# A change to a kernel

A Trainium2 kernel in raw Bass. Each change is traced through the code before it is run; then its result is given, and at the end why.

## The inputs

From the reference program:

~~~python
kernel_name = 'mk_flamingo_gated_d2_seqx_r4_f7f04f'
~~~

The reference program's inputs, by name, type and shape:

~~~text
x: float32 [1, 2048, 256]
ctx_1024: float32 [1, 1601, 256]
mask_BxS2_bf1: bool [1, 1601]
g_xattn: float32 [2]
g_ffn: float32 [2]
L0_xattn_gm: float32 [256]
L0_xattn_bm: float32 [256]
L0_xattn_gl: float32 [256]
L0_xattn_bl: float32 [256]
L0_xattn_Wq: float32 [256, 1024]
L0_xattn_Wk: float32 [256, 1024]
L0_xattn_Wv: float32 [256, 1024]
L0_xattn_Wo: float32 [1024, 256]
L0_ffn_W1: float32 [1024, 256]
L0_ffn_b1: float32 [1024]
L0_ffn_W2: float32 [256, 1024]
L0_ffn_b2: float32 [256]
L0_ffn_scale: float32 []
L1_xattn_Wq: float32 [256, 256]
L1_xattn_bq: float32 [256]
L1_xattn_Wk: float32 [256, 256]
L1_xattn_bk: float32 [256]
L1_xattn_Wv: float32 [256, 256]
L1_xattn_bv: float32 [256]
L1_xattn_Wo: float32 [256, 256]
L1_xattn_bo: float32 [256]
L1_ffn_wqkv: float32 [2, 256, 1536]
L1_ffn_q_scale: float32 [2, 64]
L1_ffn_k_scale: float32 [2, 64]
L1_ffn_wo: float32 [2, 512, 256]
L1_ffn_ln_g: float32 [2, 256]
L1_ffn_ln_b: float32 [2, 256]
L1_ffn_w1: float32 [2, 256, 1364]
L1_ffn_b1: float32 [2, 1364]
L1_ffn_w2: float32 [2, 682, 256]
L1_ffn_b2: float32 [2, 256]
~~~

## The kernel

This version passes the check below. Parts that the changes do not touch are left out, as marked.

~~~python
import numpy as np
import concourse.bass as bass
from concourse import mybir
from contextlib import ExitStack
fp32 = mybir.dt.float32
fp16 = mybir.dt.float16
bf16 = mybir.dt.bfloat16
int32 = mybir.dt.int32
ALU = mybir.AluOpType
ACT = mybir.ActivationFunctionType
AX = mybir.AxisListType
P = 128
S, D = 2048, 256
CTX = 1601
ST = S // P
CT = -(-CTX // P)
CLAST = CTX - (CT - 1) * P
DK = D // P
EPS = 1e-5
BANK = 512
# ... lines 21 to 34 left out
    return engine.scalar_tensor_tensor(out=lo, in0=x, scalar=FF_SCALE, in1=hi, op0=ALU.mult, op1=ALU.subtract)
# ... lines 36 to 51 left out
class Memory:
    def __init__(self, nc, ctx):
        self.nc, self.ctx, self.sems, self.free = nc, ctx, {}, []
        self.X = self.sbuf("X", [P, ST, D])
        self.ident = self.sbuf("ident", [P, P])
        self.gate = self.sbuf("gate", [P, 4])
        self.mean = self.sbuf("mean", [P, ST])
        self.rstd = self.sbuf("rstd", [P, ST])
        self.PS = ctx.enter_context(nc.psum_tensor("PS", [P, 8, BANK], fp32))
    def sbuf(self, name, shape, dtype=fp32):
        return self.ctx.enter_context(self.nc.sbuf_tensor(name, shape, dtype))
    def sem(self, name):
        self.sems[name] = self.free.pop() if self.free else self.ctx.enter_context(self.nc.semaphore(name))
        return self.sems[name]
    def give_back(self, prefix, sp):
        ended = [self.sems.pop(name) for name in list(self.sems) if name.startswith(prefix)]
        for sem in ended:
            sp.sem_clear(sem)
        self.free += ended
def token_statistics(nc, m, name, src, T, twice=False, sems=None, loads=None):
    sems = sems or name
    with ExitStack() as own:
        sb = lambda n, s, d=fp32: own.enter_context(nc.sbuf_tensor(f"{name}_{n}", s, d))
        stats = sb("stats", [P, T, 6])
        work = sb("work", [P, 8, T])
        mean, rstd = m.mean[:, 0:T], m.rstd[:, 0:T]
        stats_done, step = m.sem(f"{sems}_stats"), m.sem(f"{sems}_step")
        root_wanted, root_done = m.sem(f"{sems}_rootw"), m.sem(f"{sems}_root")
# ... lines 80 to 82 left out
                def _(sp):
                    loads(sp)
# ... lines 85 to 92 left out
                def chain(ins):
                    done[0] += 1
                    ins.then_inc(step, 1)
                    dve.wait_ge(step, done[0])
# ... lines 97 to 120 left out
            def _(act):
                nc.scalar.preload_act_table(ACT.Sqrt)
                for i in range(2 if twice else 1):
                    act.wait_ge(root_wanted, i + 1)
                    nc.scalar.activation(work[:, 7, :], work[:, 6, :], ACT.Sqrt).then_inc(root_done, 1)
def layernorm_transposed(nc, m, name, src, dst, dst0, groups, affine=None, twice=False, sems=None, loads=None):
# ... lines 127 to 129 left out
        staged = [own.enter_context(nc.sbuf_tensor(f"{name}_staged{i}", [P, 4, D], fp32)) for i in range(2)]
        normed, transposed, moved = m.sem(f"{sems}_normed"), m.sem(f"{sems}_tr"), m.sem(f"{sems}_mv")
# ... lines 132 to 166 left out
        for s, (c0, n) in enumerate(spans):
# ... lines 168 to 179 left out
        last = nc.vector.tensor_copy(r, m.PS[a:a + 1, 0:4, :].rearrange("p b c -> p (b c)"))
    last.then_inc(reduced, 1)
def context_attention(nc, m, x_d, ident_d, gates_d, ctx_d, mask_d, valid_d, aux_k_d, aux_q_d, affines_d, wq_d, wk_d, wv_d, wo_d):
    with ExitStack() as own:
        sb = lambda n, s, d=fp32: own.enter_context(nc.sbuf_tensor(f"a_{n}", s, d))
# ... lines 185 to 190 left out
        K_hi, K_lo = ([sb(f"K_{part}{e}", [P, KEYS], fp16) for e in range(2)] for part in ("hi", "lo"))
        Q_hi, Q_lo = ([sb(f"Q_{part}{e}", [P, S], fp16) for e in range(2)] for part in ("hi", "lo"))
        V = [sb(f"V{e}", [P, KT, P]) for e in range(2)]
        probs = [sb(f"probs{i}", [P, 2 * BANK]) for i in range(4)]
        prob_sums = [sb(f"prob_sums{i}", [P, 2 * BANK]) for i in range(2)]
        ones = sb("ones", [P, AD])
        wqkv = [sb(f"w{n}", [P, DK, P]) for n in "qkv"]
        w_hi, w_lo = ([sb(f"w{n}_{part}", [P, DK, P], fp16) for n in "qkv"] for part in ("hi", "lo"))
        W_SCALE = 64.0
        wo = sb("wo", [P, D])
# ... lines 201 to 206 left out
        squares = [[sb(f"squares{j}{i}", [P, BANK], bf16) for i in range(4)] for j in range(2)]
        head_ones = sb("head_ones", [P, 32], bf16)
        peaks, top, bound = sb("peaks", [P, 3]), sb("top", [1, 3]), sb("bound", [1, 1])
# ... lines 210 to 212 left out
        stats = [sb(f"stats{i}", [P, n, 6]) for i, n in enumerate((CT, ST))]
        work = [sb(f"work{i}", [P, 8, n]) for i, n in enumerate((CT, ST))]
        means = [(sb("ctx_mean", [P, CT]), sb("ctx_rstd", [P, CT])), (m.mean, m.rstd)]
        ctx_tile = lambda t: probs[t // 4][:, t % 4 * D:(t % 4 + 1) * D]
        staged = prob_sums
        NKU, NQU, NVU = -(-KEYS // BANK), S // BANK, -(-KT // 4)
        UNITS, NORMS = NKU + NQU + NVU, NKU + NQU
        CHUNKS = S // BANK
        STEPS = CHUNKS * KT
        MIXES = ST // 2
        SCALE = AD ** -0.5
# ... lines 224 to 249 left out
        projected, split_hi, unit_free = (m.sem(f"a_{n}") for n in ("projected", "hi", "unit_free"))
# ... lines 251 to 258 left out
        squared, normed, peaked, peaks_turned, topped, bounded = (
            m.sem(f"a_{n}") for n in ("squared", "normed", "peaked", "peaks_turned", "topped", "bounded"))
# ... lines 261 to 266 left out
        stats_done, ln_step, root_wanted, root_done = (m.sem(f"a_{n}") for n in ("stats", "ln_step", "root_wanted", "root_done"))
        ln_staged, ln_turned, ln_moved, ln_split = (m.sem(f"a_{n}") for n in ("ln_staged", "ln_turned", "ln_moved", "ln_split"))
        GROUPS = [(0, range(4 * g, min(4 * g + 4, CT)), 4 * g * P) for g in range(-(-CT // 4))]
# ... lines 270 to 284 left out
        with nc.Block() as block:
# ... lines 286 to 658 left out
            def _(dve):
                steps = [0]
                def chain(ins):
                    steps[0] += 1
                    ins.then_inc(ln_step, 1)
                    dve.wait_ge(ln_step, steps[0])
                def statistics(kind, tiles):
                    for t in tiles:
                        x = m.X[:, t, :] if kind else ctx_tile(t)
                        nc.vector.bn_stats(stats[kind][:, t, :], x).then_inc(stats_done, 1)
# ... lines 669 to 912 left out
                    for j in (2 * half_chunk, 2 * half_chunk + 1):
                        invert(PAIRS - 1, CHUNKS - 1, j)
                    scale_half(half_chunk)
                for u, bank in enumerate(LAST_MIX_BANKS):
# ... lines 917 to 923 stand in the diff
        sb = lambda n, s, d=fp32: own.enter_context(nc.sbuf_tensor(f"b_{n}", s, d))
        W1T, W2T = sb("W1T", [P, DK, H]), sb("W2T", [P, HT, D])
        b1, b2, scale = sb("b1", [P, HT]), sb("b2", [P, 2, D]), sb("scale", [P, 1])
        stats, work = sb("stats", [P, ST, 6]), sb("work", [P, 8, ST])
        staged = [sb(f"staged{i}", [P, 4, D]) for i in range(2)]
# ... lines 929 to 932 left out
        hidden_hi, hidden_lo = ([sb(f"hidden_{part}{i}", [P, HT, BANK], fp16) for i in range(2)] for part in ("hi", "lo"))
        W1_hi, W2_hi, yT_hi = sb("W1_hi", [P, DK, H], fp16), sb("W2_hi", [P, HT, D], fp16), sb("yT_hi", [P, DK, S], fp16)
        W1_lo, W2_lo, yT_lo = sb("W1_lo", [P, DK, H], fp16), sb("W2_lo", [P, HT, D], fp16), sb("yT_lo", [P, DK, S], fp16)
        out_b = [sb(f"out{i}", [P, BANK]) for i in range(2)]
        w1_in, w2_in, scaled = (m.sem(f"b_{n}") for n in ("w1_in", "w2_in", "scaled"))
        loaded, first_done, pairs_in = m.sem("b_loaded"), m.sem("b_first"), m.sem("b_pairs")
        stats_done, ln_step, root_wanted, root_done = (m.sem(f"b_{n}") for n in ("stats", "ln_step", "root_wanted", "root_done"))
        staged_done, turned, moved = (m.sem(f"b_{n}") for n in ("staged", "turned", "moved"))
        blocked, outer, updated = (m.sem(f"b_{n}") for n in ("blocked", "outer", "updated"))
        up, acted, down, biased, added = (m.sem(f"b_{n}") for n in ("up", "acted", "down", "biased", "added"))
# ... lines 943 to 945 left out
        with nc.Block() as block:
            @block.sync
            def _(sp):
                sp.dma_start(W1T[:], w1_d).then_inc(w1_in, 16)
                sp.dma_start(W2T[:], w2_d).then_inc(w2_in, 16)
                sp.dma_start(b1[:], b1_d).then_inc(loaded, 16)
                sp.dma_start(b2[:], b2_d.partition_broadcast(P)).then_inc(loaded, 16)
# ... lines 953 to 958 stand in the diff
                pool.wait_ge(w_hi, 1)
                for t in range(HT):
                    cols = slice(t * P, (t + 1) * P)
                    take_lo(nc.gpsimd, W1_lo[:, :, cols], W1T[:, :, cols], W1_hi[:, :, cols]).then_inc(w_split, 1)
                pool.wait_ge(w_hi, 2)
                take_lo(nc.gpsimd, W2_lo[:], W2T[:], W2_hi[:]).then_inc(w_split, 1)
            @block.tensor
            def _(pe):
                def turn_group(g):
                    pe.wait_ge(staged_done, g + 1)
                    if g >= 2:
                        pe.wait_ge(moved, g - 1)
                    for k in range(DK):
                        for j in range(4):
                            last = nc.tensor.transpose(m.PS[:, LN_BANK + 2 * (g % 2) + k, j * P:(j + 1) * P],
                                                       staged[g % 2][:, j, k * P:(k + 1) * P], m.ident[:])
# ... lines 975 to 990 left out
                def raise_tiles(c, tiles):
                    pe.wait_ge(y_split, c + 1)
                    for t in tiles:
                        pe.wait_ge(w_split, t + 1)
                        if c * HT + t >= 4:
                            pe.wait_ge(acted, c * HT + (t - 3))
# ... lines 997 to 1055 left out
                def chain(ins):
                    steps[0] += 1
                    ins.then_inc(ln_step, 1)
                    dve.wait_ge(ln_step, steps[0])
# ... lines 1060 to 1161 left out
CH_HEADS, CH_D = 16, 16
GROUP = 4
LH, LD = 8, 64
INNER = LH * LD
# ... lines 1166 to 1168 left out
    def __init__(self, nc, m, sources):
        self.nc, self.sources = nc, sources
        self.hi, self.lo = m.sbuf("qkv_hi", [P, DK, 3 * INNER], fp16), m.sbuf("qkv_lo", [P, DK, 3 * INNER], fp16)
        self.s = {n: m.sem(f"d_{n}") for n in self.SIGNALS}
    def load(self, sp, raw, l):
        sp.dma_start(raw[:], self.sources[l]).then_inc(self.s["w_in"], 16)
# ... lines 1175 to 1177 left out
        for k, cols in self.PIECES:
            x = raw[:, k, cols]
            nc.gpsimd.tensor_scalar(x, x, FF_SCALE, None, ALU.mult).then_inc(s["qkv_scaled"], 1)
        for i, (k, cols) in enumerate(self.PIECES):
            pool.wait_ge(s["qkv_scaled"], l * n + i + 1)
            take_hi(nc.gpsimd, self.hi[:, k, cols], raw[:, k, cols]).then_inc(s["qkv_hi"], 1)
        for i, (k, cols) in enumerate(self.PIECES):
            pool.wait_ge(s["qkv_hi"], l * n + i + 1)
            take_lo(nc.gpsimd, self.lo[:, k, cols], raw[:, k, cols], self.hi[:, k, cols]).then_inc(s["qkv_split"], 1)
def add_projected(nc, m, name, src, w, bias, gate):
    with ExitStack() as own:
        sb = lambda n, s, d=fp32: own.enter_context(nc.sbuf_tensor(f"{name}_{n}", s, d))
# ... lines 1190 to 1193 left out
        with nc.Block() as block:
# ... lines 1195 to 1212 left out
            def _(act):
                for g in range(ST // 4):
                    for k in range(DK):
                        act.wait_ge(turned, 2 * g + k + 1)
                        nc.scalar.activation(srcT[:, k, g * BANK:(g + 1) * BANK], m.PS[:, 2 * g + k, :],
                                             ACT.Copy).then_inc(moved, 1)
            @block.vector
            def _(dve):
                for u in range(ST // 2):
                    dve.wait_ge(mixed, u + 1)
                    if u >= 2:
                        dve.wait_ge(added, u - 1)
                    nc.vector.tensor_tensor(biased_sum[u % 2][:], m.PS[:, u, :], bias, ALU.add).then_inc(biased, 1)
                    dve.wait_ge(biased, u + 1)
# ... lines 1227 to 1233 stand in the diff
        wo, bo = sb("wo", [P, DK, D]), sb("bo", [P, 2, D])
        attended = sb("attended", [P, ST, D])
        bound = sb("bound", [1, 1])
        with ExitStack() as inner:
            si = lambda n, s, d=fp32: inner.enter_context(nc.sbuf_tensor(f"c_{n}", s, d))
            V = si("V", [P, CT, CH_HEADS, 32])
            xT = si("xT", [P, DK, S])
            Kop = [si(f"Kop{i}", [P, CTX], fp16) for i in range(2)]
            Qop = [si(f"Qop{i}", [P, S], fp16) for i in range(2)]
            MAX_ROWS, OPERANDS = (32, 96), 12 * 16
            rows_in, ops_in = m.sem("c_rows_in"), [m.sem(f"c_ops_in{i}") for i in range(2)]
            def load_k(sp, h):
                row = 16 * (h % 8)
                for r, part in ((0, 0), (16, 1), (48, 0)):
                    for half in range(2):
                        sp.dma_start(Kop[h % 2][64 * half + r:64 * half + r + 16, :],
                                     k_parts[part][row:row + 16, h // 8, :]).then_inc(ops_in[h % 2], 16)
            def load_q(sp, h):
                row = 16 * (h % 8)
                for r, part in ((0, 0), (16, 0), (48, 1)):
                    for half in range(2):
                        sp.dma_start(Qop[h % 2][64 * half + r:64 * half + r + 16, :],
# ... lines 1256 to 1344 stand in the diff
                                                    start=True, stop=True)
# ... lines 1346 to 1396 stand in the diff
            TURN_AT = 1
            STEP_BANKS = [(0, 2, 6)[n % 3] for n in range(2 * TILES - 1)] + [2]
            EXPED_FOR = {0: -3, 1: 0, 2: -1, 2 * TILES - 1: 2 * TILES - 2}
            partial, negated = si("partial", [P, 1, 2, ST]), si("negated", [P, ST])
            qkv_raw = si("qkv_raw", [P, DK, 3 * INNER])
            spans = [(0, CTX)]
            MAX_SCORED, MAX_REDUCED = ST * len(spans) + 1, ST * len(spans) + 2
            row_cleared, max_scored, max_reduced = (m.sem(f"c_{n}") for n in ("row_cleared", "max_scored", "max_reduced"))
            scored, exped, applied, copied = (m.sem(f"c_{n}") for n in ("scored", "exped", "applied", "copied"))
            turned, inverted, normed, values_in = (m.sem(f"c_{n}") for n in ("turned", "inverted", "normed", "values_in"))
            krows = lambda t: P if t % CT < CT - 1 else CLAST
            with nc.Block() as block:
                @block.sync
                def _(sp):
                    pw.load(sp, qkv_raw, 0)
                    for h in range(2, CH_HEADS):
                        sp.wait_ge(applied, (h - 1) * CT)
                        load_k(sp, h)
                        load_q(sp, h)
                @block.gpsimd
                def _(pool):
                    pw.split(pool, qkv_raw, 0)
                @block.tensor
                def _(pe):
                    bits = pe.value_load(bound[0:1, 0:1].bitcast(int32))
                    def maxima(e, base):
# ... lines 1423 to 1430 left out
                        for row in MAX_ROWS:
                            for t in range(ST):
                                last = nc.tensor.matmul(m.PS[row:row + 1, t // 4, (t % 4) * P:(t % 4 + 1) * P],
                                                        negated[:, t:t + 1], m.ident[:], start=True, stop=True,
                                                        tile_position=(0, row))
# ... lines 1436 to 1564 left out
GT = -(-HID // P)
DEPTH = 2
V_RING, K_RING, Z_RING = 6, 4, 3
ROOTS_FIRST, NORM_STEPS, SQUARE_CLIP = 3, 5, (1e-12 * FF_SCALE) ** 2
# ... lines 1569 to 1578 left out
    def __init__(self, sb):
        self.tables, self.scales = sb("tables", [P, 2, ST, 2, LD]), sb("scales", [P, 2, 2, LD])
        self.masks, self.wo = sb("masks", [P, 2, 2 * P]), sb("wo", [P, 4, D])
        self.w1_hi, self.w1_lo = sb("w1_hi", [P, DK, 2, GT, P], fp16), sb("w1_lo", [P, DK, 2, GT, P], fp16)
        self.w2_hi, self.w2_lo = sb("w2_hi", [P, GT, D], fp16), sb("w2_lo", [P, GT, D], fp16)
        self.raw = [sb(f"raw{i}", [P, BANK]) for i in range(RAW)]
        self.b1, self.b2, self.aff = sb("b1", [P, 2, GT]), sb("b2", [P, 2, D]), sb("aff", [P, 2, DK])
# ... lines 1586 to 1591 left out
    for dst, src in ((wm.b1, w["b1"]), (wm.b2, w["b2"].partition_broadcast(P)), (wm.aff, w["aff"])):
# ... lines 1593 to 1606 left out
        sb = lambda n, sh, d=fp32: own.enter_context(nc.sbuf_tensor(f"{name}_{n}", sh, d))
        tables, scales, masks, wo = wm.tables, wm.scales, wm.masks, wm.wo
        qkv = pw.hi, pw.lo
        zw = [sb(f"zw{i}", [P, 2 * (P + 2)]) for i in range(Z_RING)]
        zw_hi, zw_lo = ([sb(f"zw_{part}{i}", [P, DK, P], fp16) for i in range(Z_RING)] for part in ("hi", "lo"))
        kT, qT, V = sb("kT", [P, 4, K_RING, P]), sb("qT", [P, 4, P]), sb("V", [P, V_RING, LH, LD])
        squares = sb("squares", [P, 16, LD])
# ... lines 1614 to 1616 left out
        kept = sb("kept", [P, 16, LD])
        norms, minus_half = sb("norms", [P, 6, 16]), sb("minus_half", [P, 16])
        scores, probs = sb("scores", [P, LH, 2 * P]), sb("probs", [P, LH, 2 * P])
# ... lines 1620 to 1630 left out
            def _(sp):
                load_ffn(sp, wm, w, l, s)
# ... lines 1633 to 1654 left out
                def project(bank, w, c):
                    cols = slice(c * BANK, (c + 1) * BANK)
                    hi, lo = zw_hi[w % Z_RING], zw_lo[w % Z_RING]
                    for k in range(DK):
                        last = split_matmul(nc, bank, (hi[:, k, :], lo[:, k, :]), (qkv[0][:, k, cols], qkv[1][:, k, cols]),
                                            k == 0, k == DK - 1)
                    return last
# ... lines 1662 to 2053 left out
    def __init__(self, nc, m, sb, Z, shift, wm, s):
        self.nc, self.m, self.Z, self.shift, self.wm, self.s = nc, m, Z, shift, wm, s
        self.shifted = [sb(f"shifted{i}", [P, 4, D]) for i in range(2)]
        self.stats, self.work = sb("stats", [P, 4, 6]), sb("work", [P, 8, 4])
        self.mean, self.rstd = sb("mean", [P, 4]), sb("rstd", [P, 4])
        self.hT = sb("hT", [P, DK, BANK])
        self.hT_hi, self.hT_lo = ([sb(f"hT_{part}{i}", [P, DK, BANK], fp16) for i in range(2)] for part in ("hi", "lo"))
        self.steps = 0
# ... lines 2062 to 2069 left out
        nc, bank = self.nc, self.m.PS[:, self.SHIFT_BANKS[c], :]
# ... lines 2071 to 2106 left out
    def chain(self, dve, ins):
        self.steps += 1
        ins.then_inc(self.s["step"], 1)
        dve.wait_ge(self.s["step"], self.steps)
    def statistics(self, dve, l, c):
        nc, stats, work = self.nc, self.stats, self.work
# ... lines 2113 to 2117 left out
        me, mo, qe, qo = stats[:, :, 1], stats[:, :, 4], stats[:, :, 2], stats[:, :, 5]
# ... lines 2119 to 2125 left out
        self.chain(dve, nc.vector.scalar_tensor_tensor(out=work[:, 5, :], in0=work[:, 2, :], scalar=1.0 / D,
                                                       in1=work[:, 3, :], op0=ALU.mult, op1=ALU.add))
        nc.vector.tensor_tensor(work[:, 6, :], work[:, 4, :], work[:, 5, :], ALU.add).then_inc(self.s["root_wanted"], 1)
    def stage(self, dve, l, c):
        nc = self.nc
        dve.wait_ge(self.s["root_done"], l * CH + c + 1)
        self.chain(dve, nc.vector.reciprocal(self.rstd[:], self.work[:, 7, :]))
        for j in range(4):
            x = self.shifted[c % 2][:, j, :]
            last = nc.vector.tensor_scalar(x, x, self.mean[:, j:j + 1], self.rstd[:, j:j + 1], ALU.subtract, ALU.mult)
        last.then_inc(self.s["staged"], 1)
# ... lines 2137 to 2146 left out
        sb = lambda n, sh, d=fp32: own.enter_context(nc.sbuf_tensor(f"{name}_{n}", sh, d))
# ... lines 2148 to 2151 left out
        hidden_hi, hidden_lo = ([sb(f"hidden_{part}{i}", [P, GT, BANK], fp16) for i in range(2)] for part in ("hi", "lo"))
# ... lines 2153 to 2161 left out
            def _(sp):
                if after_it:
                    pw.load(sp, qkv_raw, l + 1)
                    load_attention(sp, wm, tables, after_it, s)
            @block.gpsimd
            def _(pool):
                if after_it:
                    pw.split(pool, qkv_raw, l + 1)
                for c in range(2, CH):
                    tn.copy_first_half(pool, l, c)
# ... lines 2172 to 2281 left out
def local_transformer(nc, m, tables, layers, pw, out_d):
    s = {n: m.sem(f"d_{n}") for n in ATTENTION_SIGNALS + FFN_SIGNALS}
    with ExitStack() as own:
        sb = lambda n, sh, d=fp32: own.enter_context(nc.sbuf_tensor(f"d_{n}", sh, d))
# ... lines 2286 to 2288 left out
        def loads(sp):
            load_attention(sp, wm, tables, layers[0], s)
# ... lines 2291 to 2294 left out
            def _(dve):
                for t in range(ST):
                    nc.vector.tensor_scalar(Z[:, t, :], m.X[:, t, :], m.mean[:, t:t + 1], m.rstd[:, t:t + 1],
                                            ALU.subtract, ALU.mult)
            @block.gpsimd
            def _(pool):
                nc.gpsimd.memset(shift[:], 0.0).then_inc(shift_cleared, 1)
                pool.wait_ge(shift_cleared, 1)
                nc.gpsimd.tensor_copy(shift[:, 0, 1:P], m.ident[:, 0:P - 1])
                nc.gpsimd.tensor_copy(shift[:, 1, 0:1], m.ident[:, P - 1:P])
# ... lines 2305 to 2309 left out
        with nc.Block() as block:
            @block.vector
            def _(dve):
                for c in range(4):
                    x = m.X[:, 4 * c:4 * c + 4, :].rearrange("p t d -> p (t d)")
                    nc.vector.scalar_tensor_tensor(out=x, in0=Z[:, 4 * c:4 * c + 4, :].rearrange("p t d -> p (t d)"),
                                                   scalar=m.gate[:, 3:4], in1=x, op0=ALU.mult,
                                                   op1=ALU.add).then_inc(mixed_in, 1)
            @block.sync
            def _(sp):
                for c in range(4):
                    sp.wait_ge(mixed_in, c + 1)
                    sp.dma_start(out_d[4 * c * P:4 * (c + 1) * P, :].rearrange("(t p) d -> p t d", p=P),
                                 m.X[:, 4 * c:4 * c + 4, :]).then_inc(stored, 16)
                sp.wait_ge(stored, 64)
LAYER_INPUTS = ("wqkv", "scales", "wo", "w1", "b1", "w2", "b2", "aff")
def flamingo_blocks(nc, d):
    q_parts = [nc.dram_tensor(f"q_part{i}", (P, DK, S), fp16, kind="Internal").ap() for i in range(2)]
    k_parts = [nc.dram_tensor(f"k_part{i}", (P, DK, CTX), fp16, kind="Internal").ap() for i in range(2)]
    layers = [{n: d[f"l1f_{n}{l}"] for n in LAYER_INPUTS} for l in range(DEPTH)]
    with ExitStack() as ctx:
# ... lines 2331 to 2340 stand in the diff
    half = np.arange(0, LD, 2, dtype=f)
    inv_freq = (f(1.0) / f(10000.0) ** (half / f(LD))).astype(f)
    pos = np.arange(S, dtype=f)
    angle = np.tile((pos[:, None] * inv_freq[None, :]).astype(f), 2)
    base = ((half + f(0.4 * LD)) / f(1.4 * LD)).astype(f)
    power = ((pos - S // 2) / f(P // 2)).astype(f)
    scale = np.tile((base[None, :] ** power[:, None]).astype(f), 2)
    cos, sin = np.cos(angle), np.sin(angle) * np.repeat(np.array([-1, 1], f), LD // 2)
    table = np.stack([np.stack([8 * cos * scale, cos / scale], 1), np.stack([8 * sin * scale, sin / scale], 1)])
# ... lines 2350 to 2358 left out
def lay_out(a):
    rows = lambda w, n: w.reshape(n, P, -1).transpose(1, 0, 2)
# ... lines 2361 to 2407 left out
~~~

## The check

Each version is built for the chip and then run in the instruction-level simulator with its race detector on. The run must end, and the outputs must be finite and agree with the reference within bounds. A version can fail by a data race, a semaphore race, a deadlock, NaN or inf, wrong values, a read of memory that it has not written, or a refusal by the build. The simulator fills memory that was never written with NaN and refuses most reads of bytes that still belong to an earlier tile.

## Change 1, to the kernel above

~~~diff
--- before.py
+++ after.py
@@ -917,7 +917,7 @@
                     add(PAIRS - 1, u, bank)
 H = 1024
 HT = H // P
-def lora_ffn(nc, m, w1_d, b1_d, w2_d, b2_d, scale_d):
+def lora_ffn(nc, m, w1_d, b1_d, w2_d, b2_d, scale_d, prefetch):
     CH = S // BANK
     PAIRED = 8
     with ExitStack() as own:
@@ -953,6 +953,7 @@
                 sp.dma_start(scale[:], scale_d.partition_broadcast(P)).then_inc(loaded, 16)
                 sp.wait_ge(first_done, 1)
                 sp.dma_start(pairs[:], first[1:2 * PAIRED + 1, :]).then_inc(pairs_in, 16)
+                prefetch(sp)
                 m.give_back("a_", sp)
             @block.gpsimd
             def _(pool):
@@ -1227,7 +1228,22 @@
                     x = m.X[:, 2 * u:2 * u + 2, :].rearrange("p t d -> p (t d)")
                     nc.vector.scalar_tensor_tensor(out=x, in0=biased_sum[u % 2][:], scalar=gate, in1=x,
                                                    op0=ALU.mult, op1=ALU.add).then_inc(added, 1)
-def narrow_attention(nc, m, rows_d, ctxT_d, wq_d, wk_d, wv_d, wo_d, bqk_d, bv_d, bo_d, q_parts, k_parts, pw):
+class ContextInputs:
+    def __init__(self, nc, m, own, sources):
+        sb = lambda n, s: own.enter_context(nc.sbuf_tensor(f"c_{n}", s, fp32))
+        self.sources = sources
+        self.cT, self.w = sb("cT", [P, DK * CTX]), sb("wqkv", [P, 3, DK, D])
+        self.bqk, self.bv = sb("bqk", [P, 2, 2]), sb("bv", [P, D])
+        self.loaded = m.sem("c_loaded")
+        self.LOADED = 6 * 16
+    def load(self, sp):
+        ctxT_d, wq_d, wk_d, wv_d, bqk_d, bv_d = self.sources
+        sp.dma_start(self.cT[:].rearrange("p (k n) -> p k n", k=DK), ctxT_d).then_inc(self.loaded, 16)
+        for i, w_d in enumerate((wq_d, wk_d, wv_d)):
+            sp.dma_start(self.w[:, i], w_d).then_inc(self.loaded, 16)
+        sp.dma_start(self.bqk[:], bqk_d).then_inc(self.loaded, 16)
+        sp.dma_start(self.bv[:], bv_d.partition_broadcast(P)).then_inc(self.loaded, 16)
+def narrow_attention(nc, m, ci, rows_d, wo_d, bo_d, q_parts, k_parts, pw):
     SCALE = CH_D ** -0.5
     with ExitStack() as own:
         sb = lambda n, s, d=fp32: own.enter_context(nc.sbuf_tensor(f"c_{n}", s, d))
@@ -1256,89 +1272,123 @@
                                      q_parts[part][row:row + 16, h // 8, :]).then_inc(ops_in[h % 2], 16)
             with ExitStack() as proj:
                 sp_ = lambda n, s, d=fp32: proj.enter_context(nc.sbuf_tensor(f"c_{n}", s, d))
-                cT = sp_("cT", [P, DK, CTX])
-                w = [sp_(f"w{n}", [P, DK, D]) for n in "qkv"]
-                bqk, bv = sp_("bqk", [P, 2, 2]), sp_("bv", [P, D])
-                full = [sp_("q", [P, 2, S]), sp_("k", [P, 2, CTX])]
+                cT, w, bqk, bv = ci.cT[:].rearrange("p (k n) -> p k n", k=DK), ci.w, ci.bqk, ci.bv
                 hi = [sp_("qh", [P, 2, S], fp16), sp_("kh", [P, 2, CTX], fp16)]
                 lo = [sp_("ql", [P, 2, S], fp16), sp_("kl", [P, 2, CTX], fp16)]
-                loaded, kept_q, kept_k = m.sem("c_loaded"), m.sem("c_kept_q"), m.sem("c_kept_k")
-                def loads(sp):
-                    sp.dma_start(cT[:], ctxT_d).then_inc(loaded, 16)
-                    for w_sb, w_dram in zip(w, (wq_d, wk_d, wv_d)):
-                        sp.dma_start(w_sb[:], w_dram).then_inc(loaded, 16)
-                    sp.dma_start(wo[:], wo_d).then_inc(loaded, 16)
-                    sp.dma_start(bqk[:], bqk_d).then_inc(loaded, 16)
-                    sp.dma_start(bv[:], bv_d.partition_broadcast(P)).then_inc(loaded, 16)
-                    sp.dma_start(bo[:], bo_d.partition_broadcast(P)).then_inc(loaded, 16)
-                    for i in range(2):
-                        for row in MAX_ROWS:
-                            sp.dma_start(Kop[i][row:row + 16, :], rows_d[0, :, 0:CTX]).then_inc(rows_in, 16)
-                            sp.dma_start(Qop[i][row:row + 16, :], rows_d[1, :, :]).then_inc(rows_in, 16)
-                layernorm_transposed(nc, m, "c_ln", m.X, xT, 0, 4, loads=loads)
-                projected, acted, split_hi, used = (m.sem(f"c_{n}") for n in ("projected", "acted", "hi", "used"))
-                vcleared = m.sem("c_vcleared")
-                units = [(qk, j, c0, min(BANK, n - c0)) for qk, n in ((1, CTX), (0, S)) for j in range(2)
-                         for c0 in range(0, n, BANK)]
-                NU = len(units)
-                NV = -(-CT // 2)
-                RING = 6
                 squares = [sp_("q_squares", [P, 2, S], bf16), sp_("k_squares", [P, 2, CTX], bf16)]
                 head_ones = sp_("head_ones", [P, 2, 32], bf16)
                 peaks, top = sp_("peaks", [P, 2]), sp_("top", [1, 2])
-                squared, normed, peaked, peaks_turned, topped = (
-                    m.sem(f"c_{n}") for n in ("squared", "lengths", "peaked", "peaks_turned", "topped"))
-                ones_set = m.sem("c_ones_set")
+                stats, work = sp_("stats", [P, ST, 6]), sp_("work", [P, 8, ST])
+                staged = [sp_(f"staged{i}", [P, 4, D]) for i in range(2)]
+                kept_q, kept_k, out_in = m.sem("c_kept_q"), m.sem("c_kept_k"), m.sem("c_out_in")
+                projected, acted, squared, low_done = (m.sem(f"c_{n}") for n in ("projected", "acted", "squared", "low"))
+                v_projected, v_taken = m.sem("c_v_projected"), m.sem("c_v_taken")
+                normed, peaked, peaks_turned, topped = (
+                    m.sem(f"c_{n}") for n in ("lengths", "peaked", "peaks_turned", "topped"))
+                ones_set, v_cleared, wq_scaled, bq_scaled = (
+                    m.sem(f"c_{n}") for n in ("ones_set", "v_cleared", "wq_scaled", "bq_scaled"))
+                stats_done, ln_step, root_wanted, root_done = (
+                    m.sem(f"c_{n}") for n in ("stats", "ln_step", "root_wanted", "root_done"))
+                staged_done, x_turned, x_moved = (m.sem(f"c_{n}") for n in ("staged", "x_turned", "x_moved"))
+                K_UNITS = [(1, j, c0, min(BANK, CTX - c0)) for j in range(2) for c0 in range(0, CTX, BANK)]
+                Q_UNITS = [(0, j, c0, BANK) for c0 in range(0, S, BANK) for j in range(2)]
+                units = K_UNITS + Q_UNITS
+                NK, NU, NV = len(K_UNITS), len(units), -(-CT // 2)
+                RING, TURN_BANK, LENGTHS_AT = 4, 4, 2
                 with nc.Block() as block:
                     @block.sync
                     def _(sp):
-                        for qk, n_used in ((1, NU // 2), (0, NU)):
-                            sp.wait_ge(used, n_used)
-                            parts = k_parts if qk else q_parts
-                            sp.dma_start(parts[0], hi[qk][:]).then_inc(kept_q if qk == 0 else kept_k, 16)
-                            sp.dma_start(parts[1], lo[qk][:]).then_inc(kept_q if qk == 0 else kept_k, 16)
-                            if qk:
-                                sp.wait_ge(kept_k, 32)
-                                load_k(sp, 0)
-                                load_k(sp, 1)
-                        sp.wait_ge(kept_q, 32)
-                        load_q(sp, 0)
-                        load_q(sp, 1)
+                        for i in range(2):
+                            for row in MAX_ROWS:
+                                sp.dma_start(Kop[i][row:row + 16, :], rows_d[0, :, 0:CTX]).then_inc(rows_in, 16)
+                                sp.dma_start(Qop[i][row:row + 16, :], rows_d[1, :, :]).then_inc(rows_in, 16)
+                        sp.dma_start(wo[:], wo_d).then_inc(out_in, 16)
+                        sp.dma_start(bo[:], bo_d.partition_broadcast(P)).then_inc(out_in, 16)
+                        for qk, n_done in ((1, NK), (0, NU)):
+                            sp.wait_ge(low_done, n_done)
+                            parts, kept = (k_parts, kept_k) if qk else (q_parts, kept_q)
+                            sp.dma_start(parts[0], hi[qk][:]).then_inc(kept, 16)
+                            sp.dma_start(parts[1], lo[qk][:]).then_inc(kept, 16)
+                            sp.wait_ge(kept, 32)
+                            for h in range(2):
+                                if qk:
+                                    load_k(sp, h)
+                                else:
+                                    load_q(sp, h)
+                        sp.wait_ge(out_in, 32)
+                    @block.gpsimd
+                    def _(pool):
+                        pool.wait_ge(ci.loaded, ci.LOADED)
+                        nc.gpsimd.tensor_scalar(w[:, 0], w[:, 0], SCALE, None, ALU.mult).then_inc(wq_scaled, 1)
+                        nc.gpsimd.memset(head_ones[:], 0.0).then_inc(v_cleared, 1)
+                        nc.gpsimd.memset(V[:], 0.0).then_inc(v_cleared, 1)
+                        pool.wait_ge(v_cleared, 2)
+                        nc.gpsimd.memset(V[:, :, :, CH_D:CH_D + 1], 1.0).then_inc(v_cleared, 1)
                     @block.tensor
                     def _(pe):
-                        pe.wait_ge(loaded, 128)
-                        for u, (qk, j, c0, n) in enumerate(units):
-                            if u >= RING:
-                                pe.wait_ge(acted, u - RING + 1)
-                            src = cT if qk else xT
+                        def project(us):
+                            for u in us:
+                                qk, j, c0, n = units[u]
+                                if qk == 0:
+                                    pe.wait_ge(x_moved, c0 // BANK + 1)
+                                    pe.wait_ge(wq_scaled, 1)
+                                if u >= RING:
+                                    pe.wait_ge(low_done, u - RING + 1)
+                                    pe.wait_ge(squared, u - RING + 1)
+                                src = cT if qk else xT
+                                for k in range(DK):
+                                    last = nc.tensor.matmul(m.PS[:, u % RING, 0:n], w[:, qk, k, j * P:(j + 1) * P],
+                                                            src[:, k, c0:c0 + n], start=(k == 0), stop=(k == DK - 1))
+                                last.then_inc(projected, 1)
+                        def turn_group(g):
+                            pe.wait_ge(staged_done, g + 1)
+                            if g >= 2:
+                                pe.wait_ge(x_moved, g - 1)
                             for k in range(DK):
-                                last = nc.tensor.matmul(m.PS[:, u % RING, 0:n], w[qk][:, k, j * P:(j + 1) * P],
-                                                        src[:, k, c0:c0 + n], start=(k == 0), stop=(k == DK - 1))
-                            last.then_inc(projected, 1)
-                        for v in range(NV):
-                            u = NU + v
-                            pe.wait_ge(acted, min(u - RING + 1, NU))
-                            if u - RING >= NU:
-                                pe.wait_ge(used, u - RING + 1)
-                            if v == 2:
-                                pe.wait_ge(ones_set, 1)
-                                pe.wait_ge(squared, NU)
-                                for qk, n in ((1, CTX), (0, S)):
-                                    for c in range(4):
-                                        c0 = min(c * BANK, n - BANK)
-                                        for j in range(2):
-                                            last = nc.tensor.matmul(
-                                                m.PS[32 * c:32 * c + 32, 7 - qk, :], head_ones[:, j, :],
-                                                squares[qk][:, j, c0:c0 + BANK], start=(j == 0), stop=(j == 1),
-                                                tile_position=(0, 32 * c))
-                                last.then_inc(normed, 1)
+                                for j in range(4):
+                                    last = nc.tensor.transpose(m.PS[:, TURN_BANK + 2 * (g % 2) + k, j * P:(j + 1) * P],
+                                                               staged[g % 2][:, j, k * P:(k + 1) * P], m.ident[:])
+                            last.then_inc(x_turned, 1)
+                        def lengths():
+                            pe.wait_ge(ones_set, 1)
+                            pe.wait_ge(squared, NU)
+                            pe.wait_ge(x_moved, 4)
+                            for qk, n in ((1, CTX), (0, S)):
+                                for c in range(4):
+                                    c0 = min(c * BANK, n - BANK)
+                                    for j in range(2):
+                                        last = nc.tensor.matmul(
+                                            m.PS[32 * c:32 * c + 32, 7 - qk, :], head_ones[:, j, :],
+                                            squares[qk][:, j, c0:c0 + BANK], start=(j == 0), stop=(j == 1),
+                                            tile_position=(0, 32 * c))
+                            last.then_inc(normed, 1)
+                        def values(v):
+                            bank = (NU + v) % RING
+                            if v < RING:
+                                pe.wait_ge(low_done, NU + v - RING + 1)
+                                pe.wait_ge(squared, NU + v - RING + 1)
+                            else:
+                                pe.wait_ge(v_taken, v - RING + 1)
                             for t in range(2 * v, min(2 * v + 2, CT)):
                                 rows = P if t < CT - 1 else CLAST
                                 for k in range(DK):
-                                    last = nc.tensor.matmul(m.PS[0:rows, u % RING, (t % 2) * D:(t % 2 + 1) * D],
-                                                            cT[:, k, t * P:t * P + rows], w[2][:, k, :],
+                                    last = nc.tensor.matmul(m.PS[0:rows, bank, (t % 2) * D:(t % 2 + 1) * D],
+                                                            cT[:, k, t * P:t * P + rows], w[:, 2, k, :],
                                                             start=(k == 0), stop=(k == DK - 1))
-                            last.then_inc(projected, 1)
+                            last.then_inc(v_projected, 1)
+                        pe.wait_ge(ci.loaded, ci.LOADED)
+                        project(range(0, NK - 2))
+                        turn_group(0)
+                        project(range(NK - 2, NK))
+                        turn_group(1)
+                        for g in range(4):
+                            project(range(NK + 2 * g, NK + 2 * g + 2))
+                            if g + 2 < 4:
+                                turn_group(g + 2)
+                        for v in range(NV):
+                            if v == LENGTHS_AT:
+                                lengths()
+                            values(v)
                         pe.wait_ge(peaked, 1)
                         for c in range(2):
                             last = nc.tensor.matmul(m.PS[0:1, 6, c * P:(c + 1) * P], peaks[:, c:c + 1], m.ident[:],
@@ -1346,51 +1396,112 @@
                         last.then_inc(peaks_turned, 1)
                     @block.scalar
                     def _(act):
-                        act.wait_ge(loaded, 128)
-                        for u, (qk, j, c0, n) in enumerate(units):
-                            act.wait_ge(projected, u + 1)
-                            if u == NU // 2:
-                                act.wait_ge(vcleared, 3)
-                            for dst, func, sem in ((squares, ACT.Square, squared), (full, ACT.Identity, acted)):
-                                nc.scalar.activation(dst[qk][:, j, c0:c0 + n], m.PS[:, u % RING, 0:n], func,
-                                                     bias=bqk[:, qk, j:j + 1], scale=1.0 if qk else SCALE).then_inc(sem, 1)
+                        def take(us):
+                            for u in us:
+                                qk, j, c0, n = units[u]
+                                act.wait_ge(projected, u + 1)
+                                if u == NK:
+                                    act.wait_ge(bq_scaled, 1)
+                                for dst, func, sem in ((hi, ACT.Identity, acted), (squares, ACT.Square, squared)):
+                                    nc.scalar.activation(dst[qk][:, j, c0:c0 + n], m.PS[:, u % RING, 0:n], func,
+                                                         bias=bqk[:, qk, j:j + 1]).then_inc(sem, 1)
+                        def move_group(g):
+                            act.wait_ge(x_turned, g + 1)
+                            for k in range(DK):
+                                last = nc.scalar.activation(xT[:, k, g * BANK:(g + 1) * BANK],
+                                                            m.PS[:, TURN_BANK + 2 * (g % 2) + k, :], ACT.Copy)
+                            last.then_inc(x_moved, 1)
+                        nc.scalar.preload_act_table(ACT.Sqrt)
+                        act.wait_ge(ci.loaded, ci.LOADED)
+                        take(range(0, 3))
+                        act.wait_ge(root_wanted, 1)
+                        nc.scalar.activation(work[:, 7, :], work[:, 6, :], ACT.Sqrt).then_inc(root_done, 1)
+                        nc.scalar.preload_act_table(ACT.Exp)
+                        take(range(3, NK - 2))
+                        move_group(0)
+                        take(range(NK - 2, NK))
+                        move_group(1)
+                        for g in range(4):
+                            take(range(NK + 2 * g, NK + 2 * g + 2))
+                            if g + 2 < 4:
+                                move_group(g + 2)
                     @block.vector
                     def _(dve):
-                        nc.vector.memset(V[:], 0.0)
-                        nc.vector.memset(head_ones[:], 0.0).then_inc(vcleared, 1)
-                        dve.wait_ge(vcleared, 1)
-                        nc.vector.memset(V[:, :, :, CH_D:CH_D + 1], 1.0).then_inc(vcleared, 1)
+                        steps = [0]
+                        def chain(ins):
+                            steps[0] += 1
+                            ins.then_inc(ln_step, 1)
+                            dve.wait_ge(ln_step, steps[0])
+                        def statistics():
+                            for t in range(ST):
+                                nc.vector.bn_stats(stats[:, t, :], m.X[:, t, :]).then_inc(stats_done, 1)
+                            dve.wait_ge(stats_done, ST)
+                            me, mo, qe, qo = stats[:, :, 1], stats[:, :, 4], stats[:, :, 2], stats[:, :, 5]
+                            nc.vector.tensor_tensor(work[:, 0, :], me, mo, ALU.add)
+                            nc.vector.tensor_tensor(work[:, 1, :], me, mo, ALU.subtract)
+                            nc.vector.tensor_tensor(work[:, 2, :], qe, qo, ALU.add)
+                            chain(nc.vector.memset(work[:, 3, :], EPS))
+                            nc.vector.tensor_scalar(m.mean[:], work[:, 0, :], 0.5, None, ALU.mult)
+                            nc.vector.scalar_tensor_tensor(out=work[:, 4, :], in0=work[:, 1, :], scalar=0.25,
+                                                           in1=work[:, 1, :], op0=ALU.mult, op1=ALU.mult)
+                            chain(nc.vector.scalar_tensor_tensor(out=work[:, 5, :], in0=work[:, 2, :], scalar=1.0 / D,
+                                                                 in1=work[:, 3, :], op0=ALU.mult, op1=ALU.add))
+                            nc.vector.tensor_tensor(work[:, 6, :], work[:, 4, :], work[:, 5, :],
+                                                    ALU.add).then_inc(root_wanted, 1)
+                        def low(us):
+                            for u in us:
+                                qk, j, c0, n = units[u]
+                                dve.wait_ge(acted, u + 1)
+                                nc.vector.scalar_tensor_tensor(
+                                    out=lo[qk][:, j, c0:c0 + n], in0=m.PS[:, u % RING, 0:n], scalar=bqk[:, qk, j:j + 1],
+                                    in1=hi[qk][:, j, c0:c0 + n], op0=ALU.add, op1=ALU.subtract).then_inc(low_done, 1)
+                        def stage(g):
+                            if g >= 2:
+                                dve.wait_ge(x_turned, g - 1)
+                            for j in range(4):
+                                t = g * 4 + j
+                                last = nc.vector.tensor_scalar(staged[g % 2][:, j, :], m.X[:, t, :], m.mean[:, t:t + 1],
+                                                               m.rstd[:, t:t + 1], ALU.subtract, ALU.mult)
+                            last.then_inc(staged_done, 1)
+                        statistics()
+                        low(range(0, 3))
+                        dve.wait_ge(root_done, 1)
+                        chain(nc.vector.reciprocal(m.rstd[:], work[:, 7, :]))
+                        stage(0)
+                        low(range(3, NK - 2))
+                        stage(1)
+                        low(range(NK - 2, NK))
+                        nc.vector.tensor_scalar(bqk[:, 0, :], bqk[:, 0, :], SCALE, None, ALU.mult).then_inc(bq_scaled, 1)
+                        stage(2)
+                        dve.wait_ge(bq_scaled, 1)
+                        low(range(NK, NK + 2))
+                        stage(3)
+                        low(range(NK + 2, NU))
+                        dve.wait_ge(v_cleared, 3)
                         for j in range(2):
                             last = nc.vector.tensor_reduce(head_ones[:, j, 8 * j:8 * j + 8],
                                                            m.ident[:].rearrange("p (h d) -> p h d", d=CH_D), AX.X, ALU.max)
                         last.then_inc(ones_set, 1)
-                        dve.wait_ge(loaded, 128)
-                        nc.vector.tensor_scalar(bqk[:, 0, :], bqk[:, 0, :], SCALE, None, ALU.mult).then_inc(vcleared, 1)
-                        for u, (qk, j, c0, n) in enumerate(units):
-                            cols = slice(c0, c0 + n)
-                            dve.wait_ge(acted, u + 1)
-                            nc.vector.tensor_copy(hi[qk][:, j, cols], full[qk][:, j, cols]).then_inc(split_hi, 1)
-                            dve.wait_ge(split_hi, u + 1)
-                            nc.vector.tensor_tensor(lo[qk][:, j, cols], full[qk][:, j, cols], hi[qk][:, j, cols],
-                                                    ALU.subtract).then_inc(used, 1)
                         for v in range(NV):
-                            dve.wait_ge(projected, NU + v + 1)
+                            dve.wait_ge(v_projected, v + 1)
                             for t in range(2 * v, min(2 * v + 2, CT)):
                                 rows = P if t < CT - 1 else CLAST
                                 ps = m.PS[0:rows, (NU + v) % RING, (t % 2) * D:(t % 2 + 1) * D]
                                 last = nc.vector.tensor_tensor(
                                     V[0:rows, t, :, 0:CH_D], ps.rearrange("p (h d) -> p h d", d=CH_D),
                                     bv[0:rows, :].rearrange("p (h d) -> p h d", d=CH_D), ALU.add)
-                            last.then_inc(used, 1)
-                        dve.wait_ge(normed, 1)
-                        nc.vector.tensor_reduce(peaks[:], m.PS[:, 6:8, :], AX.X, ALU.max).then_inc(peaked, 1)
+                            last.then_inc(v_taken, 1)
+                            if v == LENGTHS_AT + 1:
+                                dve.wait_ge(normed, 1)
+                                nc.vector.tensor_reduce(peaks[:], m.PS[:, 6:8, :], AX.X, ALU.max).then_inc(peaked, 1)
                         dve.wait_ge(peaks_turned, 1)
                         nc.vector.tensor_reduce(top[:], m.PS[0:1, 6, 0:2 * P].rearrange("p (c n) -> p c n", n=P),
                                                 AX.X, ALU.max).then_inc(topped, 1)
                         dve.wait_ge(topped, 1)
                         nc.vector.tensor_tensor(bound[:], top[:, 0:1], top[:, 1:2], ALU.mult)
             Vh = [si(f"Vh{i}", [P, CT, 32]) for i in range(2)]
-            probs = [si(f"probs{i}", [P, 2 * BANK]) for i in range(4)]
+            probs = [ci.cT[:, i * 2 * BANK:(i + 1) * 2 * BANK] for i in range(3)]
+            probs.append(ci.w[:, 0:2].rearrange("p i k d -> p (i k d)"))
             outT = [si(f"outT{i}", [P, BANK]) for i in range(2)]
             inverse = [si(f"inverse{i}", [P, 4, 4]) for i in range(2)]
             TILES = 2 * CT
@@ -2331,10 +2442,11 @@
         m = Memory(nc, ctx)
         context_attention(nc, m, d["x"], d["ident"], d["gates"], d["ctx"], d["mask"], d["valid"], d["aux_k"], d["aux_q"],
                           d["l0x_aff"], d["l0x_wq"], d["l0x_wk"], d["l0x_wv"], d["l0x_wo"])
-        lora_ffn(nc, m, d["l0f_w1"], d["l0f_b1"], d["l0f_w2"], d["l0f_b2"], d["l0f_scale"])
         pw = ProjectionWeights(nc, m, [w["wqkv"] for w in layers])
-        narrow_attention(nc, m, d["op_rows"], d["ctxT"], d["l1x_wq"], d["l1x_wk"], d["l1x_wv"], d["l1x_wo"],
-                         d["l1x_bqk"], d["l1x_bv"], d["l1x_bo"], q_parts, k_parts, pw)
+        with ExitStack() as early:
+            ci = ContextInputs(nc, m, early, [d[n] for n in ("ctxT", "l1x_wq", "l1x_wk", "l1x_wv", "l1x_bqk", "l1x_bv")])
+            lora_ffn(nc, m, d["l0f_w1"], d["l0f_b1"], d["l0f_w2"], d["l0f_b2"], d["l0f_scale"], ci.load)
+            narrow_attention(nc, m, ci, d["op_rows"], d["l1x_wo"], d["l1x_bo"], q_parts, k_parts, pw)
         local_transformer(nc, m, dict(rotary=d["rotary"], masks=d["masks"]), layers, pw, d["out"])
 def rotary_tables():
     f = np.float32
~~~

### Trace

1. Hunks in order.
- `lora_ffn` gains `prefetch`, called on SP before `give_back("a_")`.
- New `ContextInputs`: `cT` [128, 3202], `w` [128,3,2,256], `bqk`, `bv`, semaphore `c_loaded`, `LOADED` = 96.
- Projection block of `narrow_attention` rewritten: layernorm inlined (`stats`, `work`, `staged`), `full` removed, ring of banks 0-3, transposes in banks 4-7, lengths in banks 6-7, new GpSimd stream, `hi` written by ScalarE, `lo` computed by VectorE from PSUM, new semaphores.
- `probs` becomes views of `ci.cT` and `ci.w`.
- `flamingo_blocks`: `pw` and `ci` are allocated before `lora_ffn`.

2. Constants. CT = 13, CLAST = 65. K_UNITS: c0 = 0, 512, 1024, 1536 (n = 65), times two j, so NK = 8; NU = 16; NV = 7. `load` issues 1 + 3 + 1 + 1 = 6 DMAs, 6 × 16 = 96 = `LOADED`. PE, ScalarE and GpSimd wait for the full 96. VectorE reads `bqk` in `low` after `acted`, which follows ScalarE's wait on `ci.loaded`; `bv` likewise. `c_loaded` does not start with "a_", so that `give_back` leaves it alone.

3. SBUF during `lora_ffn`. New residents per partition: `pw.hi`+`lo` 2 × 2×1536×2 = 12288 B; `cT` 12808; `w` 6144; `bqk` 16; `bv` 1024; total 32280 B. Printed `lora_ffn` tensors: X 16384, W1T 8192, W2T 8192, b2 2048, staged 8192, hidden 4 × 8192 = 32768, W hi/lo 16384, yT hi/lo 16384, out 4096, small ones about 2000: about 114.6 KB. With the growth about 147 KB; lines 929 to 932 are left out, so the total cannot be completed, though some 60 KB remain. In the projection scope `full` (29192 B) goes and `staged`, `stats`, `work` (9088 B) come: a net shrink.

4. Deadlock check. PE order: units 0-5, turn 0, units 6-7, turn 1, 8-9, turn 2, 10-11, turn 3, 12-15, values.
- Unit 4 needs `low_done` ≥ 1 and `squared` ≥ 1: `take(0)` and `low(0)` after `statistics()`, available.
- ScalarE waits `root_wanted` after `take(0..2)`; VectorE raises it in `statistics()`, its first work.
- Turn 0 needs `stage(0)`, after `low(0..2)` and `root_done`. Unit 5 needs only `low_done` ≥ 2.
- `stage(1)` follows `low(3..5)`; turn 1 follows unit 7, which needs `low_done` ≥ 4. Met.
- Unit 8 needs `x_moved` ≥ 1 and `low_done` ≥ 5. `take(8)` needs `bq_scaled`, raised after `low(6,7)`, which need `take(6,7)` after `move_group(0)`. Met.
- `stage(2)` waits `x_turned` ≥ 1, `stage(3)` waits ≥ 2; turn 3 follows unit 11, `stage(3)` follows `low(8,9)`. Met.
- `lengths()` at v = 2 needs `ones_set`, raised before VectorE's values loop. `values(4)` needs `v_taken` ≥ 1. VectorE waits `normed` at v = 3, already raised at v = 2.
No cycle appears.

5. Ring bank reuse by PE. Unit u ≥ 4 waits `low_done` and `squared` ≥ u − 3, both readers of unit u − 4. `values(v)` for v < 4 uses bank (16+v)%4 = v and waits 13+v on both, covering unit 12+v; v = 4..6 waits `v_taken` ≥ v − 3. Writes against earlier reads are closed.

6. Readers of a ring bank among themselves. ScalarE now issues, for unit u, `(hi, ACT.Identity, acted)` first and `(squares, ACT.Square, squared)` second, both reading `m.PS[:, u % RING, 0:n]`. VectorE's `low` does `dve.wait_ge(acted, u + 1)` and then reads `in0=m.PS[:, u % RING, 0:n]`. Does anything keep that VectorE read apart from the Square read? `acted` rises when the Identity finishes; the Square is the next ScalarE instruction, with no wait before it. For u = 0: `acted` = 1 releases `low(0)` on bank 0, all 128 partitions, while the Square of unit 0 reads bank 0 and raises only `squared`. VectorE never waits on `squared` anywhere; ScalarE never waits on `low_done`. The same holds for u = 8 (bank 0) and u = 15 (bank 3). In the old code VectorE read `full` in SBUF and the order was Square then Identity, so the PSUM bank had one reader. The Trainium skill, "PSUM — Partial Sum Buffer", states that two different engines on the same bank and quadrant at once raise a collision error, a ScalarE read against a VectorE read included, with wrong data for the readers. The pair is unordered on all 16 units, and for units such as 8 and 12-15, where VectorE sits waiting on `acted`, the two start together. This is a PSUM bank conflict.

7. Banks 4-7. `turn_group(g)` for g ≥ 2 waits `x_moved` ≥ g − 1, the reader of the same pair. `lengths()` waits `x_moved` ≥ 4 before writing banks 6-7. VectorE reduces `PS[:, 6:8, :]` after `normed`; PE rewrites bank 6 after `peaked`. Meanwhile PE's `values` touch banks 0-3 only. Closed by those waits.

8. In-place scaling. `w[:, 0]` on GpSimd (SBUF only, legal) follows `ci.loaded`; PE's Q units wait `wq_scaled`; K units read `w[:, 1]`, other bytes. `bqk[:, 0, :]` is scaled on VectorE; ScalarE waits `bq_scaled` at u = 8, VectorE waits too; K units read `bqk[:, 1]`. Value: SCALE·(xW) + SCALE·b, as before; SCALE = 0.25 is exact.

9. GpSimd memsets. `head_ones` and `V` raise `v_cleared` to 2, the wait precedes the ones column, and VectorE waits 3 before writing `head_ones` and `V`. In order.

10. Statistics. `work[:, 0..2]` are written before `chain(memset)`, `mean` and `work[:, 4]` before the second chain, `rstd` is chained before `stage(0)`. The chained increment sits on the last instruction only; the Trainium skill, "PSUM — Partial Sum Buffer", gives VectorE's queue as strict FIFO. No separate fault is shown.

11. `low` operands: one PSUM tensor input, `hi` fp16 in SBUF, pointer scalar in SBUF, all starting at partition 0; output fp16 in SBUF. `hi[qk]` is written by the Identity before `acted`. Legal. SP stores `hi`, `lo` after `low_done` 8 and 16, then waits `kept` ≥ 32 before `load_k`/`load_q`.

12. `probs` views. 3 × 1024 = 3072 ≤ 3202 columns of `cT`; `w[:, 0:2]` is 2×2×256 = 1024 contiguous floats. Their users lie in the next block, in lines left out. `wo`, `bo` are covered by `sp.wait_ge(out_in, 32)`.

13. Weighing. Counts, bank reuse by PE, space and operands close. The one open place is step 6: the VectorE read and the ScalarE Square read of one ring bank carry no ordering on any schedule, from unit 0 on. Since both are reads, a detector blind to such pairs would let the run pass; otherwise it should stop there. The forecast is a PSUM bank conflict, reported as a data race.

Verdict before the run: it fails with a data race (chance of passing: 22 in 100).

### Result

The version failed with a data race.

~~~text
PsumBankConflict: PSUM bank conflict (core 0): DVE READ(PS) and the earlier Activation READ(PS) both use PSUM bank 0, partitions 0-31, and nothing orders them: the earlier instruction is Activation instruction #1235 and engine DVE is only synchronized with Activation instructions through #1234.
Prior Instruction I-67176 : ACT Activation out=[dt.bfloat16@c_k_squares_set:[[3202, 128], [1, 512]]] in=[dt.float32@PS_set:[[4096, 128], [1, 512]], dt.float32@c_bqk_set+2:[[4, 128], [1, 1]], 1, 0] func=ActivationFunctionType.Square  update:S[a_aux_done]++1
Current Instruction I-67268 : DVE TensorScalarPtr wait:S[a_stats]>=1 out=[dt.float16@c_kl_set:[[3202, 128], [1, 512]]] in=[dt.float32@PS_set:[[4096, 128], [1, 512]], dt.float32@c_bqk_set+2:[[4, 128], [1, 1]], dt.float16@c_kh_set:[[3202, 128], [1, 512]]] op0=AluOpType.add reverse0=False op1=AluOpType.subtract reverse1=False apply_transpose=False is_tensor_scalar_addr=False is_scalar_tensor_tensor=True is_tensor_tensor_scan=False negate_second_output=False  update:S[a_gate_done]++1
~~~

## Trying a fix

Step 6 found this fault. In the message, Activation #1235 is the `Square` of unit 0, reading bank 0; the DVE read is `low` of unit 0, released by `acted` >= 1 and synchronized only through #1234, the `Identity`. The repair can supply DVE's missing wait on `squared`.

~~~diff
--- before.py
+++ after.py
@@ -1453,4 +1453,5 @@
                                 qk, j, c0, n = units[u]
                                 dve.wait_ge(acted, u + 1)
+                                dve.wait_ge(squared, u + 1)
                                 nc.vector.scalar_tensor_tensor(
                                     out=lo[qk][:, j, c0:c0 + n], in0=m.PS[:, u % RING, 0:n], scalar=bqk[:, qk, j:j + 1],
~~~

Each `low` now starts after both ScalarE reads of its bank, and the next use of that bank already waits for `low_done`. The `Square` directly follows the `Identity` and waits for nothing, so the new wait adds no cycle, no increment and no space. Banks 4 to 7 show no similar pair. The remaining risk is a later fault, hidden until now, such as one in the left-out users of the `probs` views. Chance of passing: 85 in 100.

The patched version passed the check.

The run confirms that the added wait on `squared` closes the reported conflict and that no other fault shows in the check; the patched version was not run on a chip. The patch cures the fault. It gives up the overlap of each `low` with its own unit's `Square` and keeps the rest of the change. Another place to mend is `take`: with the `Square` issued before the `Identity`, `acted` would cover both reads.

## Why change 1 failed

The rule comes from the Trainium skill, "PSUM — Partial Sum Buffer": two engines on one bank and quadrant at once collide, read against read included. In the earlier kernel the Square came first, `acted` rose on ScalarE's last read of the bank, and VectorE read `full` in SBUF.

By that page a chip would be harmed whenever the two reads overlap: the collision error is raised and colliding readers mostly get wrong data (not run on a chip).

The trace in hindsight. Step 6 decided it. One step is false in a detail that did not matter: step 4 says unit 5 needs only `low_done` ≥ 2, but `pe.wait_ge(squared, u - RING + 1)` also makes it wait for `squared` ≥ 2, which `take(range(0, 3))` raises. The result settles the doubt of step 13: the detector does report two unordered reads of one bank by different engines. It also shows that the build accepted the space and operands of steps 3 and 11. Steps 3 and 12 rested on left-out lines and said so; the patched version passed with both as they stand. Step 6's remark that the two reads start together for units 8 and 12-15 is a timing guess that no run tested. The trace named no second fault, and the pass of the patched version showed none.

To carry over. When a change gives a PSUM bank a second reading engine, check that each of its accesses is ordered, by a wait on either side, before or after every access of the other engine to that bank and quadrant, not only after the one that produces the data it needs; two reads collide too.
